# A change to a kernel

A Trainium2 kernel in Tile. Each change is traced through the code before it is run; then its result is given, and at the end why.

## The inputs

From the reference program:

~~~python
kernel_name = 'mk_cond_resid_d1_seqx_r2_c37050'
_drawn_inputs = setup_inputs
def setup_inputs(seed: int=0):
    np.random.seed(seed)
    _w = jnp.asarray
    def _rec_inputs():
        import jax
        import jax.numpy as jnp
        _rk = jax.random.key(seed)
        x = 7.22e-05 + 1 * jax.random.normal(jax.random.fold_in(_rk, 1), (8, 512, 1024), jnp.float32)
        _lenS = 512 - jax.random.randint(jax.random.fold_in(_rk, 7), (8,), 0, max(1, 512 // 4) + 1, jnp.int32)
        _lenS2 = 512 - jax.random.randint(jax.random.fold_in(_rk, 8), (8,), 0, max(1, 512 // 4) + 1, jnp.int32)
        cond_2048 = jax.random.bernoulli(jax.random.fold_in(_rk, 11), 0.5063, (8, 1024)).astype(jnp.float32)
        return (x, cond_2048)
    x, cond_2048 = _rec_inputs()
    def _L0_cond_setup():
        import jax, jax.numpy as jnp
        import numpy as np
        NH = 8
        NEG = -1e+30
        key = jax.random.key(seed)
        k1, k2, k3, k4 = jax.random.split(key, 4)
        B, D, T = (4, 512, 1024)
        x = jax.random.normal(k1, (B, D, T), dtype=jnp.float32)
        mask = jax.random.randint(k2, (B, T), 0, 2).astype(jnp.float32)
        lim = float(np.sqrt(6.0 / (D + D)))
        Wq = jax.random.uniform(k3, (D, D), dtype=jnp.float32, minval=-lim, maxval=lim)
        Wo = jax.random.uniform(k4, (D, D), dtype=jnp.float32, minval=-lim, maxval=lim)
        return {'x': x, 'mask': mask, 'Wq': Wq, 'Wo': Wo}
    _L0_cond_all = _L0_cond_setup()
    _L0_cond_in = {k: v for k, v in _L0_cond_all.items() if k in ('Wq', 'Wo')}
    del _L0_cond_all
    return {'x': x, 'cond_2048': cond_2048, 'L0_cond_Wq': _L0_cond_in['Wq'], 'L0_cond_Wo': _L0_cond_in['Wo']}
def setup_inputs(seed=0):
    import zlib
    import numpy as np
    out = dict(_drawn_inputs(seed))
    spreads = {}
    factors = {}
    for name, (base, spread) in spreads.items():
        noise = np.random.default_rng([zlib.crc32(name.encode()), seed]).standard_normal(out[name].shape)
        drawn = base * np.exp(spread * noise) if base else spread * noise
        out[name] = jnp.asarray(drawn.astype(out[name].dtype))
    for name, factor in factors.items():
        out[name] = (out[name] * factor).astype(out[name].dtype)
    return out
~~~

## The kernel

This version passes the check below. Parts that the changes do not touch are left out, as marked.

~~~python
import math
from collections import defaultdict, deque
from contextlib import ExitStack
import concourse.bass as bass
import concourse.tile as tile
from concourse import mybir
from concourse.masks import make_identity
from concourse._compat import with_exitstack
F32 = mybir.dt.float32
I32 = mybir.dt.int32
BF16 = mybir.dt.bfloat16
AF = mybir.ActivationFunctionType
ALU = mybir.AluOpType
AX = mybir.AxisListType
PSUM = bass.MemoryType.PSUM
DRAM = bass.MemoryType.DRAM
NH = 8
NEG = -1e30
BIG = 3.0e38
Q = 32
SHORT = 536
LONG = 576
TINY = 1e-26
@with_exitstack
def attention_of_all_tokens(ctx, tc, x, mask, out, ident, wqT, woT):
    nc = tc.nc
    B, D, T = x.shape
    P = 128
    DK = D // NH
    SCALE = 1.0 / math.sqrt(DK)
    ND = D // P
    NT = T // P
    NB = 512
    NN = T // NB
    G = NB // P
    A = P // Q
    sb = ctx.enter_context(tc.tile_pool(name="gsb", bufs=2))
    ps = ctx.enter_context(tc.tile_pool(name="gps", bufs=2, space=PSUM))
    dr = ctx.enter_context(tc.tile_pool(name="gdr", bufs=2, space=DRAM))
    def bank(name):
        return ps.tile([P, NB], F32, tag="t", name=name, bufs=4)
    xs, cqs, ncs, npens = {}, {}, {}, {}
    def load_batch(b):
        xs[b] = []
        for c in range(ND):
            xt = sb.tile([P, T], F32, tag="x", name=f"x_{b}_{c}", bufs=ND)
            nc.sync.dma_start(xt, x[b, c * P : (c + 1) * P, :])
            xs[b].append(xt)
    def load_mask(b):
        cq = sb.tile([P, NT], F32, tag="cq", name=f"cq_{b}")
        with nc.allow_non_contiguous_dma(reason="a column of the mask"):
            nc.sync.dma_start(cq, mask[b].rearrange("(t p) -> p t", p=P))
        n = sb.tile([P, NB], F32, tag="nc", name=f"nc_{b}")
# ... lines 54 to 59 left out
        npen = sb.tile([P, T], F32, tag="npen", name=f"npen_{b}")
# ... lines 61 to 64 left out
    def prep_tasks(b, pr):
        nm = f"{b}_{pr}"
        qT = sb.tile([P, T], F32, tag="qT", name=f"qT_{nm}", bufs=1)
        def project(n):
# ... lines 69 to 81 left out
            for h in range(2):
                rows = slice(h * DK, (h + 1) * DK)
                q2 = sb.tile([P, T], F32, tag="q2", name=f"q2_{nm}_{h}", bufs=3)
# ... lines 85 to 87 left out
                k2 = sb.tile([P, NB], F32, tag="k2", name=f"k2_{nm}_{h}", bufs=3)
                nc.gpsimd.tensor_tensor(k2, q2[:, 0:NB], ncs[b], ALU.mult)
                q2s[b, pr, h], k2s[b, pr, h] = q2, k2
        def values():
            v = sb.tile([P, T], F32, tag="v", name=f"v_{nm}", bufs=1)
            nc.vector.transpose(
                v.rearrange("p (j b) -> p b j", j=Q), qT.rearrange("p (b j) -> p b j", j=Q)
            )
            vds[b, pr] = dr.tile([P, T], F32, tag="vd", name=f"vd_{nm}", bufs=3)
            nc.sync.dma_start(vds[b, pr], v)
        return [lambda n=n: project(n) for n in range(NN)] + [values]
    vds = {}
    def spread(b, pr, h):
        if (b, pr) not in vds:
            return
        v4 = sb.tile([P, DK, T // Q], F32, tag="v4", name=f"v4_{b}_{pr}_{h}", bufs=2)
        for a in range(A):
            nc.sync.dma_start(
                v4[a * Q : (a + 1) * Q, :, :].rearrange("i (d j) b -> i d (j b)", d=2),
                vds[b, pr][h * DK : (h + 1) * DK, :].rearrange("(d i) n -> i d n", i=Q),
            )
        v4s[b, pr, h] = v4
    es, rs, sums, ris, tes, rbs, cTs, avs = {}, {}, {}, {}, {}, {}, {}, {}
    def scores(u):
# ... lines 112 to 114 left out
        s = ps.tile([P, T], F32, tag="s", name=f"s_{nm}")
# ... lines 116 to 124 left out
        if c == 0:
            sums[b, pr, h] = sb.tile([P, NT], F32, tag="sum", name=f"sum_{nm}")
            rs[b, pr, h] = sb.tile([P, T // Q, NT, Q], F32, tag="r", name=f"r_{nm}")
        e = sb.tile([P, T], F32, tag="e", name=f"e_{nm}", bufs=3)
        least = sb.tile([P, 1], F32, tag="least", name=f"least_{nm}", bufs=4)
# ... lines 130 to 136 left out
    def turn(u):
        b, pr, h, c = u
        nc.vector.transpose(
            rs[b, pr, h][:, :, c, :], es.pop(u).rearrange("p (b j) -> p b j", j=Q)
        )
    def invert(head):
        ris[head] = sb.tile([P, NT], F32, tag="ri", name="ri_%d_%d_%d" % head)
        nc.vector.reciprocal(ris[head], sums.pop(head))
    def shares(head):
# ... lines 146 to 148 left out
        pt = bank(f"pr_{nm}")
        nc.tensor.transpose(pt[:NT, :P], ri, ident)
        rt = sb.tile([NT, P], F32, tag="rt", name=f"rt_{nm}")
        nc.scalar.copy(rt, pt[:NT, :P])
        row = dr.tile([NT, P], F32, tag="row", name=f"row_{nm}")
        nc.sync.dma_start(row, rt)
        if h == 0:
            rbs[b, pr] = sb.tile([P, T], F32, tag="rb", name=f"rb_{nm}", bufs=1)
# ... lines 157 to 160 left out
    def attend(head, part):
# ... lines 162 to 166 left out
        av = avs[head]
# ... lines 168 to 180 left out
        rows = slice(h * DK, (h + 1) * DK)
        if h == 0:
            tes[b, pr] = [
                sb.tile([P, NT, A, Q], F32, tag=f"te{m}", name=f"te{m}_{nm}", bufs=1)
                for m in range(2)
            ]
            cTs[b, pr] = [
                sb.tile([P, NB], F32, tag="cT", name=f"cT_{nm}_{n}", bufs=10) for n in range(NN)
# ... lines 189 to 208 left out
    def output(b, ec, n):
        nm = f"{b}_{ec}_{n}"
        cols = slice(n * NB, (n + 1) * NB)
        xr = sb.tile([P, NB], F32, tag="xr", name=f"xr_{nm}")
# ... lines 213 to 222 left out
        o = sb.tile([P, NB], F32, tag="o", name=f"o_{nm}")
# ... lines 224 to 226 left out
    order = [(b, pr) for b in range(B) for pr in range(ND)]
    heads = [(b, pr, h) for b, pr in order for h in range(2)]
    preps, outs = deque(), deque()
    with tc.manual_schedule():
# ... lines 231 to 236 left out
        last = None
        for i in range(len(heads) + 1):
            head = heads[i] if i < len(heads) else None
            before = heads[i - 1] if i else None
            if head:
# ... lines 242 to 246 left out
                elif pr == ND - 2 and b + 1 < B:
                    load_batch(b + 1)
                    load_mask(b + 1)
            for s in range(NT // 2):
                for c in (2 * s, 2 * s + 1):
                    if head:
                        scores((*head, c))
                    if last:
                        turn(last)
                        if last[3] == NT - 1:
                            invert(last[:3])
                    last = (*head, c) if head else None
                if s in (1, 2) and before:
                    attend(before, s - 1)
                    if s == 2 and order.index(before[:2]) + 1 < len(order):
                        spread(*order[order.index(before[:2]) + 1], before[2])
                if s in (0, 3):
                    if preps:
# ... lines 265 to 271 left out
def attention_of_kept_tokens(ctx, tc, x, mask, wq, wo, out, ident, wqT, woT, verdict, flag):
    nc = tc.nc
    B, D, T = x.shape
    P = 128
    DK = D // NH
    SCALE = 1.0 / math.sqrt(DK)
    ND = D // P
    NT = T // P
    NB = 512
    NN = T // NB
    A = P // Q
    NQ = 4
    G16 = D // Q
    TQ = T // A
    KQ = TQ // Q
    XB = 4
    GB = 6
    OB = 4
    WARM = 5
    NC = -(-LONG // P)
    LAST = NC - 1
    LP = LAST * P
    W = NC * P
    WQ = LP + DK
    R = LP + Q
    assert LP < SHORT <= LP + Q and LONG == LP + DK and DK == P // 2
    NK = KH = END = 0
    sizes, places, slots = [], [], []
    heads = [slice(h * DK, (h + 1) * DK) for h in range(2)]
    def fit_to(n):
        nonlocal NK, KH, END
        NK, KH, END = n, n // 2, n - LP
        assert 0 < END <= Q
        sizes[:] = [P] * LAST + [Q]
        places[:] = [slice(Q + c * P, Q + (c + 1) * P) for c in range(LAST)] + [slice(0, Q)]
        slots[:] = [slice(c * P, (c + 1) * P) for c in range(LAST)] + [slice(NK - Q, NK)]
    sb = ctx.enter_context(tc.tile_pool(name="fsb", bufs=2))
    ps = ctx.enter_context(tc.tile_pool(name="fps", bufs=2, space=PSUM))
    dr = ctx.enter_context(tc.tile_pool(name="fdr", bufs=2, space=DRAM))
    keep = ctx.enter_context(tc.tile_pool(name="keep", bufs=1))
    within = keep.tile([P, Q], F32, name="within")
    key = keep.tile([P, NC], F32, name="key")
    kept = keep.tile([P, B], F32, name="kept")
    origin = keep.tile([P, NT], I32, name="origin")
    block_origin = keep.tile([P, B, KQ], I32, name="block_origin")
    pads = keep.tile([P, B, NC], F32, name="pads")
    pens = keep.tile([P, B, NC], F32, name="pens")
    blanks = keep.tile([P, B, NC], F32, name="blanks")
    low = keep.tile([P, 2, LAST], F32, name="low")
    lowest = keep.tile([P, Q], F32, name="lowest")
    sums = [keep.tile([P, 2, NC], F32, name=f"sums_{i}") for i in range(2)]
    ris = [keep.tile([P, Q], F32, name=f"ris_{i}") for i in range(2)]
    turned = keep.tile([B * A, KQ, B * A], F32, name="turned")
    tick = keep.tile([1, 1], F32, name="tick")
    mark_of = keep.tile([1, 1], F32, name="mark_of")
    seen = {}
    ranks = dr.tile([B * A, TQ], F32, name="ranks", bufs=1)
    first_ranks = dr.tile([A, TQ], F32, name="first_ranks", bufs=1)
    rows_of_x = [dr.tile([T + 1, D], F32, name=f"xd_{b}", bufs=1) for b in range(B)]
    def bank(name, tag="t"):
        return ps.tile([P, NB], F32, tag=tag, name=name, bufs=2)
    weights = {}
    xs, xbars, xins, xcs, searches = {}, {}, {}, {}, {}
    stores = [[], []]
    homes_of_x = [keep.tile([P, G16, TQ], F32, name=f"x_{i}") for i in range(XB)]
    for b in range(B):
        xs[b] = homes_of_x[b % XB]
    def by_quarter(t, a):
        return t.rearrange("(g f) (a n) -> a f g n", f=Q, a=A)[a]
    def load_half(b, r):
        cols = slice(r * TQ // 2, (r + 1) * TQ // 2)
        for a in range(A):
            nc.sync.dma_start(
                xs[b][a * Q : (a + 1) * Q, :, cols], by_quarter(x[b], a)[:, :, cols]
            )
    def turn(b, i):
        n = TQ // NQ
        xt = sb.tile([P, n // Q, D], F32, tag="xt", name=f"xt_{b}_{i}", bufs=2)
        nc.vector.transpose(
            xt.rearrange("p k (g f) -> p k g f", f=Q),
            xs[b][:, :, i * n : (i + 1) * n].rearrange("p g (k t) -> p k g t", t=Q),
        )
        def store():
            to = rows_of_x[b][:T, :].rearrange("(p k) c -> p k c", p=P)
            nc.sync.dma_start(to[:, i * n // Q : (i + 1) * n // Q, :], xt)
        stores[1].append(store)
    first = homes_of_x[XB - 1].rearrange("p (d r) n -> p d (r n)", d=ND)
    def load_first():
        for r in range(2):
            cols = slice(r * T // 2, (r + 1) * T // 2)
            for d in range(ND):
                nc.sync.dma_start(first[:, d, cols], x[0, d * P : (d + 1) * P, cols])
    def turn_first():
        for a in range(A):
            tag, bufs = ("e", 4) if a > 1 else ("xt", 2)
            xt = sb.tile([P, 2, D], F32, tag=tag, name=f"xt_0_{a}", bufs=bufs)
            for r in range(2):
                pt = bank(f"x_{a}_{r}", ("t", "av")[r])
                at = a * TQ + r * P
                for d in range(ND):
                    nc.tensor.transpose(
                        pt[:, d * P : (d + 1) * P], first[:, d, at : at + P], ident
                    )
                (nc.scalar.copy, nc.vector.tensor_copy)[r](xt[:, r, :], pt)
                nc.sync.dma_start(rows_of_x[0][at : at + P, :], xt[:, r, :])
    def add_first(d):
        if d == 0:
            xbars[0] = sb.tile([P, ND], F32, tag="xbar", name="xbar_0")
        nc.vector.tensor_reduce(xbars[0][:, d : d + 1], first[:, d, :], axis=AX.X, op=ALU.add)
    def end_rows(b):
        nc.gpsimd.dma_start(rows_of_x[b][T : T + 1, :], seen["zero"])
    def add_features(b, i):
        if i == 0:
            xbars[b] = sb.tile([P, G16], F32, tag="xbar", name=f"xbar_{b}")
        cols = slice(i * ND, (i + 1) * ND)
        nc.vector.tensor_reduce(xbars[b][:, cols], xs[b][:, cols, :], axis=AX.X, op=ALU.add)
    def place_ranks(b):
        rank = sb.tile([P, T], F32, tag="rank", name=f"rank_{b}", bufs=1)
        found = sb.tile([P, NC], F32, tag="found", name=f"found_{b}")
        if b:
            source = sb.tile([P, NC], I32, tag="source", name=f"source_{b}")
        else:
            source = keep.tile([P, NC], I32, name="source_0")
        searches[b] = rank, found, source
    def load_ranks(b, queue=None):
        place_ranks(b)
        of = ranks[b * A : (b + 1) * A, :] if b else first_ranks
        (queue or nc.sync).dma_start(
            searches[b][0], of.rearrange("a n -> (a n)").partition_broadcast(P)
        )
    def search(b, i, by_sign=False):
        rank, found, source = searches[b]
        junk = sb.tile([P, T], BF16, tag="junk", name=f"junk_{b}_{i}", bufs=1)
        col = slice(i, i + 1)
        n = T - i * P
        if by_sign:
# ... lines 408 to 423 left out
    def hold(at):
        if at:
            pair, c = at
            e = es[pair, c]
            nc.gpsimd.tensor_copy(tick, e[0:1, 0, 0, 0:1] if c < LAST else e[0:1, 0, 0:1])
    def gather(b, i, at=None):
# ... lines 430 to 433 left out
        xin = sb.tile([P, D], F32, tag="xin", name=f"xin_{b}_{i}", bufs=NC)
# ... lines 435 to 441 left out
    def place_tokens(b):
        if b not in xcs:
            xcs[b] = sb.tile([P, ND, NK + 1], F32, tag="xc", name=f"xc_{b}", bufs=2)
# ... lines 445 to 449 left out
        pt = bank(f"xc_{b}_{i}", tag)
# ... lines 451 to 460 left out
    def put_mean(b):
        place_tokens(b)
        if b == 0:
            nc.vector.tensor_scalar(xcs[b][:, :, NK], xbars[0], 1.0 / T, None, ALU.mult)
            return
        pm = bank(f"mean_{b}")
        for q in range(A):
            nc.tensor.matmul(
                pm[q * Q : (q + 1) * Q, :ND], within, xbars[b][:, q::A], start=True, stop=True
            )
        nc.vector.tensor_scalar(xcs[b][:, :, NK], pm[:, :ND], 1.0 / T, None, ALU.mult)
    qTs, qms, vs, tops, biases, shares = {}, {}, {}, {}, {}, {}
    def project(pair, hf, late=False):
        b, pr = pair
        nm = f"{b}_{pr}"
        if hf == 0:
            qTs[pair] = sb.tile([P, WQ], F32, tag="qT", name=f"qT_{nm}", bufs=2)
# ... lines 478 to 491 left out
    def copy_queries(pair, hf, pq):
        qT, nm = qTs[pair], "%d_%d" % pair
        note(nc.scalar.copy(qT[:, hf * KH : (hf + 1) * KH], pq[:, :KH]))
        if hf == 1:
            nc.scalar.copy(
                qT[:, NK:WQ], pq[:, KH - (WQ - NK) : KH]
            )
            qms[pair] = sb.tile([P, 1], F32, tag="qm", name=f"qm_{nm}", bufs=4)
            nc.vector.tensor_copy(qms[pair], pq[:, KH : KH + 1])
    pqs, ended = {}, {}
    def sweep(pair, k):
        b, pr = pair
        nm = f"{b}_{pr}"
        if k == 0:
            qTs[pair] = sb.tile([P, WQ], F32, tag="qT", name=f"qT_{nm}", bufs=2)
            pqs[pair] = [bank(f"pq_{nm}_{hf}") for hf in range(2)]
        for d in range(ND):
            for r in range(2):
# ... lines 510 to 512 left out
                for h in range(2):
# ... lines 514 to 521 left out
                    if k == 1 and ended:
                        tc.add_manual_dep(mm.ins, ended.pop("by"), behind, reason="other row tiles' banks")
        if k:
            finish_queries(pair, pqs.pop(pair))
    def finish_queries(pair, pq):
        qT = qTs[pair]
        for hf in range(2):
            note(nc.scalar.copy(qT[:, hf * KH : (hf + 1) * KH], pq[hf][:, :KH]))
        nc.scalar.copy(
            qT[:, NK:WQ], pq[1][:, KH - (WQ - NK) : KH]
        )
        qms[pair] = sb.tile([P, 1], F32, tag="qm", name="qm_%d_%d" % pair, bufs=4)
        nc.vector.tensor_copy(qms[pair], pq[1][:, KH : KH + 1])
    def turn_values(pair, by=None):
        nm = "%d_%d" % pair
        qT = qTs[pair]
        v = vs[pair] = sb.tile([P, NC, P], F32, tag="v", name=f"v_{nm}", bufs=2)
# ... lines 539 to 553 left out
    def square(pair):
        sq = sb.tile([P, NC, P], F32, tag="sq", name="sq_%d_%d" % pair, bufs=1)
        nc.scalar.activation(sq, vs[pair], AF.Square)
        return sq
    def top_of(pair, sq):
        nm = "%d_%d" % pair
        lengths = sb.tile([P, 2 * NC], F32, tag="len", name=f"len_{nm}")
        nc.vector.tensor_reduce(
            lengths,
            sq.rearrange("p c (h d) -> p (c h) d", h=2),
            axis=AX.X,
            op=ALU.add,
        )
        tops[pair] = sb.tile([P, 1], F32, tag="top", name=f"top_{nm}")
        nc.vector.tensor_reduce(tops[pair], lengths, axis=AX.X, op=ALU.max)
    def bias_of(pair, first=False):
# ... lines 570 to 573 left out
        else:
            pt = ps.tile([P, 2, NB], F32, tag="s", name=f"top_{nm}")
        top = tops.pop(pair)
        m = sb.tile([P, 1], F32, tag="m", name=f"m_{nm}")
# ... lines 578 to 592 left out
        biases[pair] = sb.tile([P, NC], F32, tag="bias", name=f"bias_{nm}")
        nc.vector.tensor_scalar(biases[pair], pens[:, b, :], m, None, ALU.add)
    def blank_share(pair):
        b, pr = pair
        nm = f"{b}_{pr}"
        share = sb.tile([P, NC], F32, tag="share", name=f"share_{nm}")
        nc.scalar.activation(share, biases[pair], AF.Exp)
        nc.vector.tensor_tensor(share, share, blanks[:, b, :], ALU.mult)
        nc.vector.tensor_tensor(share, pads[:, b, :], share, ALU.subtract)
        shares[pair] = share
# ... lines 603 to 605 left out
    def note(read):
        reader[0] = reader[0] or read.ins.name
    raw, latest = {}, {}
    def products(pair, c):
        qT, nm = qTs[pair], "%d_%d_%d" % (*pair, c)
        if c < LAST:
            s = [ps.tile([P, 2, NB], F32, tag="s", name=f"s_{nm}_{h}") for h in range(2)]
# ... lines 613 to 625 left out
        else:
            s = ps.tile([P, 2, NB], F32, tag="s", name=f"s_{nm}")
# ... lines 628 to 638 left out
    def scores(pair, c):
        if (pair, c) not in raw:
            products(pair, c)
        of = raw.pop((pair, c))
        nm = "%d_%d_%d" % (*pair, c)
        acc = sums[pair[1] % 2]
        if c < LAST:
            e = sb.tile([P, 2, 2, KH], F32, tag="e", name=f"e_{nm}", bufs=4)
        else:
            e = sb.tile([P, 2, KH], F32, tag="el", name=f"el_{nm}")
# ... lines 649 to 660 left out
    def weigh(pair, c, cross):
# ... lines 662 to 666 left out
        for r in range(2):
            rows = slice(r * DK, (r + 1) * DK)
            hf = r ^ cross
            for h in range(2):
# ... lines 671 to 677 left out
                if reader[1]:
                    tc.add_manual_dep(mm.ins, reader[1], behind, reason="other row tiles' banks")
                    reader[1] = None
    def weigh_behind(pair, before, c):
        cross = c in (2, 4)
        if c == 0 and not before:
            return
        reader[1], reader[0] = reader[0] or (c != 1 and pair and latest["by"]), None
        if c == 0:
            weigh(before, LAST - 1, cross)
            weigh(before, LAST, cross)
            return
        if c > 1:
            weigh(pair, c - 2, cross)
        weigh(pair, c - 1, cross)
    def place_contexts(pair):
        cTs[pair] = sb.tile([P, NK], F32, tag="cT", name="cT_%d_%d" % pair, bufs=2 * ND - 1)
        return cTs[pair]
    def end_values(pair):
        cT = place_contexts(pair)
        for hf, av in enumerate(avs.pop(pair)):
            read = nc.scalar.copy(cT[:, hf * KH : (hf + 1) * KH], av[:, :KH])
        ended["by"] = read.ins.name
    def end_values_last(pair):
        cT = place_contexts(pair)
        for hf, av in enumerate(avs.pop(pair)):
            cols = slice(hf * KH, (hf + 1) * KH)
            nc.vector.tensor_tensor(cT[:, cols], av[:, :KH], plain[pair][:, cols], ALU.mult)
        nc.vector.tensor_copy(cT[:, NK - 1 : NK], qms.pop(pair))
    def spread(pair, inv):
        rb = sb.tile([P, W], F32, tag="rb", name="rb_%d_%d" % pair)
        rbs[pair] = rb.rearrange("p (c a j) -> p a c j", a=A, j=Q)
        plain[pair] = rb
        for at, n in ((0, LAST), (LAST, 1)):
# ... lines 712 to 722 left out
    def inverses(pair):
        b, pr = pair
        acc, ri = sums[pr % 2], ris[pr % 2]
        nc.vector.tensor_tensor(
            acc, acc, shares.pop(pair).unsqueeze(1).to_broadcast([P, 2, NC]), ALU.add
        )
        inv = ri[:, : 2 * NC].rearrange("p (h c) -> p h c", h=2)
        nc.vector.tensor_scalar(inv[:, :, :LAST], acc[:, :, :LAST], TINY, None, ALU.max)
        nc.vector.reciprocal(inv[:, :, :LAST], inv[:, :, :LAST])
        nc.vector.tensor_copy(inv[:, :, LAST], acc[:, :, LAST])
        return inv
    def keep_lowest(pair):
        acc = sums[pair[1] % 2]
        nc.vector.tensor_tensor(low, low, acc[:, :, :LAST], ALU.min)
    def invert(pair):
# ... lines 738 to 740 left out
        rt = sb.tile([P, Q], F32, tag="rt", name=f"rt_{b}_{pr}")
        nc.vector.transpose(rt, ri)
        keep_lowest(pair)
        row = dr.tile([P, Q], F32, tag="row", name=f"row_{b}_{pr}")
        nc.sync.dma_start(row, rt)
        rb = sb.tile([P, A, NC * Q], F32, tag="rb", name=f"rb_{b}_{pr}")
        for h in range(2):
            part = row.rearrange("(a q) j -> a (q j)", a=A)[:, h * NC * Q : (h + 1) * NC * Q]
            nc.sync.dma_start(rb[h * DK : (h + 1) * DK], part.partition_broadcast(DK))
        rbs[pair] = rb.rearrange("p a (c j) -> p a c j", j=Q)
    def sum_last(pair):
        rb = rbs[pair]
        end = rb[:, 0, LAST, :]
        nc.vector.tensor_tensor(end, end, rb[:, A // 2, LAST, :], ALU.add)
        nc.vector.tensor_tensor(lowest, lowest, end, ALU.min)
        nc.vector.tensor_scalar(end, end, TINY, None, ALU.max)
        nc.vector.reciprocal(end, end)
    def contexts(pair):
        sum_last(pair)
        cT, rb = cTs[pair], rbs.pop(pair)
        full = cT[:, :LP].rearrange("p (c a j) -> p a c j", a=A, j=Q)
        nc.vector.tensor_tensor(full, full, rb[:, :, :LAST, :], ALU.mult)
        nc.vector.tensor_tensor(cT[:, LP:], cT[:, LP:], rb[:, 0, LAST, :END], ALU.mult)
        nc.vector.tensor_copy(cT[:, NK - 1 : NK], qms.pop(pair))
    ods, gs = {}, {}
    def place_outputs(b):
        if b not in ods:
            ods[b] = dr.tile([R, D], F32, tag="od", name=f"od_{b}")
        return ods[b]
    def output(b, i, ahead=False):
        n = sizes[i]
        parts = P // n
        w = D // parts
        po = bank(f"po_{b}_{i}")
        for pr in range(ND):
            for j in range(parts):
                nc.tensor.matmul(
                    po[j * n : (j + 1) * n, :w],
# ... lines 779 to 784 left out
        oc = sb.tile([P, D], F32, tag="oc", name=f"oc_{b}_{i}", bufs=OB)
        made = nc.scalar.copy(oc[:, :w], po[:, :w])
        if not ahead:
            note(made)
        nc.gpsimd.dma_start(od[places[i], :].rearrange("n (j w) -> j n w", j=parts), oc[:, :w])
    partials = {}
    def begin_output(b, i, tag="t"):
        n = sizes[i]
        parts = P // n
        w = D // parts
        if tag == "t":
            po = bank(f"pa_{b}_{i}")
        else:
            po = ps.tile([P, 2, NB], F32, tag=tag, name=f"pa_{b}_{i}")[:, 0, :]
        for pr in range(ND - 1):
            for j in range(parts):
                nc.tensor.matmul(
                    po[j * n : (j + 1) * n, :w],
                    cTs[b, pr][:, slots[i]],
                    woT[:, pr, j * w : (j + 1) * w],
                    start=(pr == 0),
                    stop=(pr == ND - 2),
                )
        pa = sb.tile([P, D], F32, tag="xin", name=f"pa_{b}_{i}", bufs=NC)
        note(nc.scalar.copy(pa[:, :w], po[:, :w]))
        partials[i] = pa
    def end_output(b, i, tag):
        n = sizes[i]
        parts = P // n
        w = D // parts
        od = place_outputs(b)
        po = bank(f"po_{b}_{i}", tag)
        for j in range(parts):
            nc.tensor.matmul(
                po[j * n : (j + 1) * n, :w],
                cTs[b, ND - 1][:, slots[i]],
                woT[:, ND - 1, j * w : (j + 1) * w],
                start=True,
                stop=True,
            )
        oc = sb.tile([P, D], F32, tag="oc", name=f"oc_{b}_{i}", bufs=OB)
        nc.vector.tensor_tensor(oc[:, :w], po[:, :w], partials[i][:, :w], ALU.add)
        nc.sync.dma_start(od[places[i], :].rearrange("n (j w) -> j n w", j=parts), oc[:, :w])
    def place_blocks():
        for a in range(A):
            nc.vector.tensor_copy(
                block_origin[a * Q : (a + 1) * Q, :, :],
                turned.rearrange("t k (b a) -> t b k a", a=A)[:, :, :, a],
            )
        by_chunk = turned[:, :, (B - 1) * A : B * A].rearrange("t (h k) a -> t k a h", h=2)
        for k in range(A):
            nc.vector.tensor_copy(
                origin[k * Q : (k + 1) * Q, :].rearrange("t (a h) -> t a h", h=2),
                by_chunk[:, k, :, :],
            )
    def fetch(b, i, at):
        hold(at)
        g = sb.tile([P, D], F32, tag="g", name=f"g_{b}_{i}", bufs=GB)
        nc.gpsimd.indirect_dma_start(
            out=g,
            out_offset=None,
            in_=ods[b],
            in_offset=bass.IndirectOffsetOnAxis(ap=block_origin[:, b, i : i + 1], axis=0),
        )
        gs[b, i] = g
    def finish_block(b, i):
        whole = sb.tile([P, G16, Q], F32, tag="whole", name=f"whole_{b}_{i}", bufs=2)
        nc.vector.transpose(whole, gs.pop((b, i)).rearrange("p (g f) -> p g f", f=Q))
        part = xs[b][:, :, i * Q : (i + 1) * Q]
        nc.gpsimd.tensor_tensor(part, whole, part, ALU.add)
        n = KQ // 2
        if (i + 1) % n == 0:
            cols = slice((i + 1 - n) * Q, (i + 1) * Q)
            def store():
                for a in range(A):
                    nc.sync.dma_start(
                        by_quarter(out[b], a)[:, :, cols], xs[b][a * Q : (a + 1) * Q, :, cols]
                    )
            stores[0].append(store)
    def load_last():
        xs[B] = homes_of_x[B % XB].rearrange("p (d r) n -> p d (r n)", d=ND)
        for d in range(ND):
            nc.sync.dma_start(xs[B][:, d, :], x[B - 1, d * P : (d + 1) * P, :])
    def fetch_last(b, of):
        for i in of:
            tag, bufs = ("xin", NC) if i < NT - GB else ("g", GB)
            g = sb.tile([P, D], F32, tag=tag, name=f"g_{b}_{i}", bufs=bufs)
            rows = min(R, Q + (i // 2 + 1) * TQ)
            nc.gpsimd.indirect_dma_start(
                out=g,
                out_offset=None,
                in_=ods[b][:rows, :],
                in_offset=bass.IndirectOffsetOnAxis(ap=origin[:, i : i + 1], axis=0),
            )
            gs[b, i] = g
    def finish_tokens(b, i):
        xr = xs[B][:, :, i * P : (i + 1) * P]
        pt = bank(f"o_{b}_{i}", ("t", "av")[i % 2])
        for d in range(ND):
            cols = slice(d * P, (d + 1) * P)
            nc.tensor.transpose(pt[:, cols], gs[b, i][:, cols], ident)
        nc.vector.tensor_tensor(xr, pt.rearrange("p (d t) -> p d t", d=ND), xr, ALU.add)
        if i in (3, 5, 7):
            cols = slice((0 if i == 3 else i - 1) * P, (i + 1) * P)
            nc.sync.dma_start(
                out[b, :, cols].rearrange("(d p) t -> p d t", p=P), xs[B][:, :, cols]
            )
    def issue_stores():
        for store in stores[1]:
            store()
        stores[1] = stores[0]
        stores[0] = []
    pairs = [(b, pr) for b in range(B) for pr in range(ND)]
    def place_row(nm, e):
        weights[nm, e] = sb.tile([P, D], F32, tag="g", name=f"{nm}_{e}", bufs=GB)
    def load_row(w, nm, e):
        if (nm, e) not in weights:
            place_row(nm, e)
        nc.sync.dma_start(weights[nm, e], w[e * P : (e + 1) * P, :])
    def load_wo():
        for e in range(ND):
            load_row(wo, "wo", e)
    def turn_weights(wT, nm, d):
        pt = bank(f"{nm}_t{d}")
        for e in range(ND):
            nc.tensor.transpose(
                pt[:, e * P : (e + 1) * P], weights[nm, e][:, d * P : (d + 1) * P], ident
            )
        note(nc.scalar.copy(wT[:, d, :], pt))
    def turn_row(wT, nm, e):
        pt = bank(f"{nm}_r{e}")
        for d in range(ND):
            cols = slice(d * P, (d + 1) * P)
            nc.tensor.transpose(pt[:, cols], weights[nm, e][:, cols], ident)
        note(nc.scalar.copy(wT[:, :, e * P : (e + 1) * P], pt.rearrange("p (d f) -> p d f", d=ND)))
    def early():
        BA = B * A
        mrow = keep.tile([BA, TQ], F32, name="mrow")
        nc.sync.dma_start(mrow, mask.rearrange("b (a n) -> (b a) n", a=A))
        load_first()
        make_identity(nc, ident)
        ones = keep.tile([BA, P], F32, name="ones")
        nc.gpsimd.memset(ones, 1.0)
        upto = sb.tile([P, 3, TQ], F32, tag="e", name="upto", bufs=4)
        order = upto[:, 2, :]
        plainly = sb.tile([P, 2, TQ], F32, tag="g", name="plainly", bufs=GB)
        at = keep.tile([P, 2], F32, name="at")
        at_first = keep.tile([P, 2], F32, name="at_first")
        fold = keep.tile([P, 1], F32, name="fold")
        before = keep.tile([BA, B, A], F32, name="before")
        same = keep.tile([BA, B], F32, name="same")
        def count(t, pattern, mult):
            nc.gpsimd.iota(
                t,
                pattern=pattern,
                base=0,
                channel_multiplier=mult,
                allow_small_or_imprecise_dtypes=True,
            )
        def where(t, src, pattern, op, base, mult):
            nc.gpsimd.affine_select(
                t, src, pattern=pattern, compare_op=op, fill=0.0, base=base, channel_multiplier=mult
            )
        count(order, [[1, TQ]], 0)
        count(at_first, [[P, 2]], 1)
        count(at, [[A, 2]], KQ)
        for k in range(A):
            nc.gpsimd.memset(fold[k * Q : (k + 1) * Q, :], float(k * (1 - KQ * Q)))
        where(same, ones[:, :B], [[-A, B]], ALU.is_ge, 0, 1)
        where(same, same, [[A, B]], ALU.is_ge, A - 1, -1)
        nc.gpsimd.tensor_copy(before, same.unsqueeze(2).to_broadcast([BA, B, A]))
        where(before, before, [[A, B], [1, A]], ALU.is_gt, 0, -1)
        count(key, [[P, NC]], 1)
        for ri in ris:
            nc.gpsimd.memset(ri, 1.0)
        for h in range(2):
            nc.vector.tensor_scalar(
                plainly[:, h, :], order, at_first[:, h : h + 1], None, ALU.is_ge
            )
        totals = keep.tile([BA, 2], F32, name="totals")
        spread = sb.tile([BA, 3, TQ], F32, tag="e", name="spread", bufs=4)
        odd = spread[:, 2, :]
        nc.vector.tensor_reduce(totals[:, 0:1], mrow, axis=AX.X, op=ALU.add)
        nc.vector.tensor_tensor(odd, mrow, mrow, ALU.mult)
        nc.vector.tensor_tensor(odd, odd, mrow, ALU.not_equal)
        nc.vector.tensor_reduce(totals[:, 1:2], odd, axis=AX.X, op=ALU.add)
        nc.vector.tensor_copy(spread[:, 0:2, :], totals.unsqueeze(2).to_broadcast([BA, 2, TQ]))
        nc.vector.tensor_scalar(at, at, fold, None, ALU.add)
        for h in range(2):
            nc.vector.tensor_scalar(upto[:, h, :], order, at[:, h : h + 1], None, ALU.is_ge)
        pt = bank("mcol_t")
# ... lines 976 to 979 left out
        mcol = keep.tile([P, 2 * BA], F32, name="mcol")
        nc.scalar.copy(mcol, pt[:, : 2 * BA])
        def rank_rows(nm, n, by, tag="t"):
# ... lines 983 to 1000 left out
        first_rank = keep.tile([A, TQ], F32, name="first_rank_row")
# ... lines 1002 to 1008 left out
        most = keep.tile([P, 2], F32, name="most")
        nc.vector.tensor_scalar(most[:, 1:2], pk[:, B : B + 1], float(T), None, ALU.mult)
        nc.vector.tensor_scalar(key[DK:P, LAST:NC], key[DK:P, LAST:NC], float(-DK), None, ALU.add)
        seen["between"] = keep.tile([P, NC], F32, name="between")
        nc.vector.tensor_scalar(seen["between"], key, 0.5, None, ALU.add)
        nc.vector.tensor_reduce(most[:, 0:1], kept, axis=AX.X, op=ALU.max)
        nc.vector.tensor_tensor(most[:, 0:1], most[:, 0:1], most[:, 1:2], ALU.add)
        nc.vector.tensor_scalar(verdict, most[:, 0:1], float(2 * T), None, ALU.min)
        nc.vector.tensor_reduce(
            within, ident.rearrange("p (a f) -> p f a", a=A), axis=AX.X, op=ALU.add
        )
        seen["zero"] = sb.tile([1, D], F32, tag="oc", name="zero", bufs=OB)
        nc.gpsimd.memset(seen["zero"], 0.0)
        end_rows(0)
        turn_first()
        pr = rank_rows("rank_t", BA, upto)
        rank = keep.tile([BA, TQ], F32, name="rank_row")
        nc.scalar.copy(rank, pr[:BA, :TQ])
        nc.scalar.copy(
            rank[:A, :].rearrange("p (t k) -> p k t", k=KQ),
            first_rank.rearrange("p (k t) -> p k t", k=KQ),
        )
        nc.gpsimd.dma_start(ranks, rank)
        seen["mrow"], seen["rank"] = mrow, rank
        for e in range(2):
            load_row(wq, "wq", e)
# ... lines 1035 to 1037 left out
        for b in range(B):
            nc.vector.tensor_scalar(pads[:, b, :], key, kept[:, b : b + 1], None, ALU.is_ge)
        nc.vector.tensor_scalar(pens, pads, NEG, None, ALU.mult)
        for i in range(NC):
            if i < ND:
                add_first(i)
            search(0, i, True)
        warm(WARM)
        turn_row(wqT, "wq", 0)
    def mark(nm, copy=None):
        pt = bank(f"mark_{nm}")
        nc.tensor.matmul(
            pt[heads[0], 0:1], ident[heads[0], heads[0]], ident[heads[0], 0:1], start=True, stop=True
        )
        note((copy or nc.vector.tensor_copy)(mark_of, pt[0:1, 0:1]))
    def warm(n, w=4):
        pt = bank("warm")[:, : w * P].rearrange("p (d f) -> p d f", d=w)
        for i in range(n):
            nc.tensor.matmul(
                pt, ident, ident.unsqueeze(1).to_broadcast([P, w, P]), start=True, stop=True
            )
    def count_blanks():
        for c in range(LAST):
            nc.vector.tensor_scalar(blanks[:, :, c], kept, -1.0, float(NK), ALU.mult, ALU.add)
        nc.vector.tensor_scalar(
            blanks[:DK, :, LAST], kept[:DK, :], -1.0, float(KH), ALU.mult, ALU.add
        )
        nc.vector.tensor_scalar(blanks[:DK, :, LAST], blanks[:DK, :, LAST], 0.0, None, ALU.max)
        nc.vector.tensor_scalar(
            blanks[DK:P, :, LAST], kept[DK:P, :], -1.0, float(NK), ALU.mult, ALU.add
        )
        nc.vector.tensor_scalar(
            blanks[DK:P, :, LAST], blanks[DK:P, :, LAST], float(KH), None, ALU.min
        )
    def place_all():
        mrow, rank = seen["mrow"], seen["rank"]
        homes = sb.tile([B * A, 2, TQ], F32, tag="oc", name="homes", bufs=OB)
        home, wrap = homes[:, 0, :], homes[:, 1, :]
        seen["home"] = home
        nc.vector.tensor_scalar(home, rank, float(-NK), None, ALU.add)
        nc.vector.tensor_tensor(
            home.rearrange("p (t k) -> p t k", k=KQ),
            home.rearrange("p (t k) -> p t k", k=KQ),
            mrow.rearrange("p (k t) -> p t k", k=KQ),
            ALU.mult,
        )
        nc.vector.tensor_scalar(home, home, float(NK - 1 + Q), None, ALU.add)
        nc.vector.tensor_scalar(wrap, home, float(R), float(-NK), ALU.is_ge, ALU.mult)
        nc.vector.tensor_tensor(home, home, wrap, ALU.add)
    def turn_places():
        nc.vector.transpose(turned, seen["home"].rearrange("p (t k) -> p k t", k=KQ))
    def plan():
        todo = defaultdict(list)
        held = {}
        def put(b, pr, c, task, *args, rank=0):
            todo[b, pr, c].append((rank, task, args))
        def squares(pair):
            held[pair] = square(pair)
        for p, (b, pr) in enumerate(pairs[:-1]):
            ahead = pairs[p + 1]
            if p:
                put(b, pr, 1, sweep, ahead, 1, rank=5)
            put(b, pr, 2, turn_values, ahead, rank=5)
            early = pr in (1, 2) or not b and pr < 3
            put(b, pr, 2 if early else 3, squares, ahead, rank=7.9 if early else 5)
            put(b, pr, 3, lambda pair: top_of(pair, held.pop(pair)), ahead, rank=0 if early else 7.9)
            put(b, pr, 4, bias_of, ahead, rank=-1 if 0 < b < B - 1 else 6.4)
            put(b, pr, 4, blank_share, ahead, rank=6.5)
        for n in range(1, B):
            b = n - 2
            if n == 1:
# ... lines 1109 to 1113 left out
                turned = [(0, 2, 2), (0, 2, 2), (0, 2, 3), (0, 2, 4), (0, 2, 4)]
            else:
                put(b, 1, 3, load_ranks, n)
                put(b, 2, 0, load_half, n, 0)
# ... lines 1118 to 1127 left out
            def rank_in(slot):
                return 4 if slot[2] == 1 else 8
            for i in range(NQ):
                put(*turns[i], turn, n, i, rank=rank_in(turns[i]))
                put(*feats[i], add_features, n, i, rank=rank_in(feats[i]))
            for i in range(NC):
                put(*finds[i], search, n, i, rank=rank_in(finds[i]))
                put(*takes[i], gather, n, i, (takes[i][:2], takes[i][2]), rank=2)
                by = nc.scalar.copy if turned[i] == (0, 2, 3) else None
                put(*turned[i], collect, n, i, "t", by, rank=5.5 if i in (0, 2) else 6.5)
            put(*mean, put_mean, n, rank=5.5)
        for b in range(B - 1):
            nxt = b + 1
            if b < B - 2:
# ... lines 1142 to 1150 left out
                ends = [(nxt + 1, *at) for at in ends]
            else:
                put(nxt, 0, 4, output, b, 0, rank=6)
                put(nxt, 1, 2, output, b, LAST, rank=6)
                put(nxt, 1, 3, output, b, 1, rank=6)
                put(nxt, 1, 4, output, b, 2, rank=6)
                put(nxt, 1, 4, output, b, 3, rank=6.2)
                slots = [(2, 0), (2, 1), (2, 2), (2, 2), (2, 3), (2, 3), (2, 4), (2, 4)]
                ends = [(2, 3), (2, 4), (2, 4), (3, 1), (3, 1), (3, 1), (3, 2), (3, 2)]
                slots = [(nxt, *at) for at in slots]
                ends = [(nxt, *at) for at in ends]
            for i in range(NT):
                put(*slots[i], fetch, b, i, (slots[i][:2], slots[i][2]), rank=3)
            for i, at in enumerate(ends):
                put(*at, finish_block, b, i, rank=8)
        last = B - 1
        put(last, 1, 3, load_last)
        for i, j in enumerate((0, 1, LAST)):
            put(last, 3, 2 + i, begin_output, last, j, rank=7)
        for d in range(ND):
            put(0, 3, 3 + d // 2, turn_weights, woT, "wo", d, rank=7)
        for at in ((0, 0), (0, 1), (last, 0)):
            put(*at, 3, mark, "%d_%d" % at, nc.scalar.copy if at == (0, 1) else None, rank=6)
        put(0, 2, 1, load_wo)
        for r in range(2):
            put(1, r, 1, load_half, 0, r, rank=8)
        for e in (2, 3):
            put(0, 0, e - 1, turn_row, wqT, "wq", e, rank=4)
        put(0, 1, 0, place_all, rank=8)
        put(0, 1, 0, turn_places, rank=8.1)
        put(0, 2, 0, place_blocks, rank=8)
        return todo
    def late(n):
# ... lines 1184 to 1192 left out
        for e in range(2, ND):
            place_row("wq", e)
        nc.gpsimd.tensor_copy(weights["wq", 2][:, 0:1], xins[0][LAST - 1][:, 0:1])
        for e in range(2, ND):
            load_row(wq, "wq", e)
# ... lines 1198 to 1200 left out
        copies = (nc.scalar.copy, nc.vector.tensor_copy)
        warm(3)
        for i in range(NC):
            collect(0, i, ("t", "av")[i % 2], copies[i % 2])
            if i < 2:
                warm(1, 2)
            if i * P + sizes[i] >= KH > i * P:
                project(pairs[0], 0)
        put_mean(0)
# ... lines 1210 to 1221 left out
        inv = None
        for p, pair in enumerate(pairs):
            b, pr = pair
            before = pairs[p - 1] if p else None
            final = p + 1 == len(pairs)
            for c in range(NC):
                scores(pair, c)
                if c == 0 and before and not final:
                    sweep(pairs[p + 1], 0)
                tasks = sorted(todo[b, pr, c], key=lambda t: t[0])
                for rank, task, args in tasks:
                    if rank < 0:
                        task(*args)
                weigh_behind(pair, before, c)
                if c == 0 and before:
                    end_values(before)
                    if final:
                        inv = inverses(before)
                    else:
                        invert(before)
                for rank, task, args in tasks:
# ... lines 1243 to 1258 left out
                issue_stores()
        last = pairs[-1]
        weigh_behind(None, last, 0)
        inv = inverses(last)
        spread(last, inv)
        begin_output(B - 1, LAST - 1, "s")
        issue_stores()
        issue_stores()
        sum_last(last)
        end_values_last(last)
        for j, i in enumerate((LAST, 0, 1)):
            end_output(B - 1, i, ("t", "av")[j % 2])
        fetch_last(B - 1, range(2))
        begin_output(B - 1, LAST - 2, "s")
        for j, i in enumerate((LAST - 1, LAST - 2)):
            end_output(B - 1, i, ("av", "t")[j])
        fetch_last(B - 1, range(2, NT))
        warm(2)
        keep_lowest(last)
        worst = sb.tile([P, 2], F32, tag="worst", name="worst")
        nc.vector.tensor_reduce(
            worst[:, 0:1], low.rearrange("p h c -> p (h c)"), axis=AX.X, op=ALU.min
        )
        nc.vector.tensor_reduce(worst[:, 1:2], lowest, axis=AX.X, op=ALU.min)
        nc.vector.tensor_tensor(worst[:, 0:1], worst[:, 0:1], worst[:, 1:2], ALU.min)
        pt = bank("worst_t")
        nc.tensor.transpose(pt[:1, :P], worst[:, 0:1], ident)
        one = sb.tile([1, 1], F32, tag="one", name="one")
        nc.vector.tensor_reduce(one, pt[:1, :P], axis=AX.X, op=ALU.min)
        nc.vector.tensor_scalar(one, one, TINY, None, ALU.is_lt)
        nc.vector.tensor_copy(flag, one)
        for i in range(NT):
            finish_tokens(B - 1, i)
            if i < NT - 1:
                warm(1, 2)
    return early, late
@with_exitstack
def turn_all_weights(ctx, tc, weights, ident):
    nc = tc.nc
    P, ND, D = weights[0][1].shape
    sb = ctx.enter_context(tc.tile_pool(name="wsb", bufs=2 * ND))
    ps = ctx.enter_context(tc.tile_pool(name="wps", bufs=2, space=PSUM))
    for k, (w, wT) in enumerate(weights):
        rows = []
        for e in range(ND):
            t = sb.tile([P, D], F32, tag="w", name=f"w_{k}_{e}")
            nc.sync.dma_start(t, w[e * P : (e + 1) * P, :])
            rows.append(t)
        for d in range(ND):
            pt = ps.tile([P, D], F32, tag="wt", name=f"wt_{k}_{d}")
            for e in range(ND):
                nc.tensor.transpose(
                    pt[:, e * P : (e + 1) * P], rows[e][:, d * P : (d + 1) * P], ident
                )
            nc.scalar.copy(wT[:, d, :], pt)
# ... lines 1314 to 1322 left out
):
    nc = tc.nc
    B, D, T = x.shape
    P = 128
    ND = D // P
    const = ctx.enter_context(tc.tile_pool(name="const", bufs=1))
    ident = const.tile([P, P], F32, name="ident")
    wqT = const.tile([P, ND, D], F32, name="wqT")
    woT = const.tile([P, ND, D], F32, name="woT")
    verdict = const.tile([P, 1], I32, name="verdict")
    flag = const.tile([1, 1], I32, name="flag")
# ... lines 1334 to 1347 left out
_INS = ['x', 'cond_2048', 'L0_cond_Wq', 'L0_cond_Wo']
_OUTS = [((8, 512, 1024), 'float32')]
def kernel(**inputs):
# ... lines 1351 to 1357 left out
    for name in _INS:
        a = _np.ascontiguousarray(inputs[name])
        arrays[f"in_{name}_dram"] = a
        args.append(nc.dram_tensor(f"in_{name}_dram", a.shape, _mybir.dt.from_np(a.dtype), kind="ExternalInput").ap())
    for i, (shape, dtype) in enumerate(_OUTS):
        dt = _mybir.dt.from_np(_np.dtype(dtype))
        args.append(nc.dram_tensor(f"out_{i}_dram", shape, dt, kind="ExternalOutput").ap())
# ... lines 1365 to 1370 left out
~~~

## The check

Each version is built for the chip and then run in the instruction-level simulator with its race detector on. The run must end, and the outputs must be finite and agree with the reference within bounds. A version can fail by a data race, a semaphore race, a deadlock, NaN or inf, wrong values, a read of memory that it has not written, or a refusal by the build. The simulator fills memory that was never written with NaN and refuses most reads of bytes that still belong to an earlier tile. Tile gives a tile its slot at its first write; tiles of one tag take their slots in the order in which the code first writes them, while other ready work may be reordered; a deadlock over slots is found when the kernel is built.

## Change 1, to the kernel above

~~~diff
--- before.py
+++ after.py
@@ -326,6 +326,7 @@
     mark_of = keep.tile([1, 1], F32, name="mark_of")
     seen = {}
     ranks = dr.tile([B * A, TQ], F32, name="ranks", bufs=1)
+    last_homes = dr.tile([1, TQ], F32, name="last_homes", bufs=1)
     first_ranks = dr.tile([A, TQ], F32, name="first_ranks", bufs=1)
     rows_of_x = [dr.tile([T + 1, D], F32, name=f"xd_{b}", bufs=1) for b in range(B)]
     def bank(name, tag="t"):
@@ -825,6 +826,50 @@
         oc = sb.tile([P, D], F32, tag="oc", name=f"oc_{b}_{i}", bufs=OB)
         nc.vector.tensor_tensor(oc[:, :w], po[:, :w], partials[i][:, :w], ALU.add)
         nc.sync.dma_start(od[places[i], :].rearrange("n (j w) -> j n w", j=parts), oc[:, :w])
+        ocs[i] = oc
+    ocs, chosen = {}, {}
+    def load_homes():
+        seen["homes"] = sb.tile([P, TQ], F32, tag="rank", name="last_homes", bufs=1)
+        nc.sync.dma_start(
+            seen["homes"], last_homes.rearrange("a n -> (a n)").partition_broadcast(P)
+        )
+    def choose(i):
+        free = homes_of_x[(B - 1) % XB].rearrange("p g n -> p (g n)")
+        chosen[i] = free[:, i * TQ : (i + 1) * TQ]
+        n = sizes[i]
+        for a in range(P // n):
+            rows = slice(a * n, (a + 1) * n)
+            nc.vector.tensor_scalar(
+                chosen[i][rows, :].rearrange("p (k t) -> p k t", k=KQ),
+                seen["homes"][rows, :].rearrange("p (t k) -> p k t", k=KQ),
+                key[rows, i % LAST : i % LAST + 1],
+                float(-a * n if i == LAST else Q),
+                ALU.subtract,
+                ALU.is_equal,
+            )
+    def deal_quarter(b, ds):
+        xr = xs[B][:, ds, T - TQ :]
+        pt = bank(f"dealt_{ds.start}", ("t", "av")[ds.start % 4 // 2])
+        order = (LAST, 0, 1, LAST - 1, LAST - 2)
+        for d in range(ds.start, ds.stop):
+            at = pt[:, (d - ds.start) * TQ : (d - ds.start + 1) * TQ]
+            for i in order:
+                n = sizes[i]
+                rows = slice(d * n, (d + 1) * n) if i == LAST else slice(0, P)
+                cols = slice(0, P) if i == LAST else slice(d * P, (d + 1) * P)
+                nc.tensor.matmul(
+                    at,
+                    ocs[i][rows, cols],
+                    chosen[i][rows, :],
+                    start=(i == order[0]),
+                    stop=(i == order[-1]),
+                )
+        nc.vector.tensor_tensor(xr, pt.rearrange("p (d t) -> p d t", t=TQ), xr, ALU.add)
+    def store_quarter(b, a):
+        cols = slice(a * TQ, (a + 1) * TQ)
+        nc.sync.dma_start(
+            out[b, :, cols].rearrange("(d p) t -> p d t", p=P), xs[B][:, :, cols]
+        )
     def place_blocks():
         for a in range(A):
             nc.vector.tensor_copy(
@@ -884,11 +929,8 @@
             cols = slice(d * P, (d + 1) * P)
             nc.tensor.transpose(pt[:, cols], gs[b, i][:, cols], ident)
         nc.vector.tensor_tensor(xr, pt.rearrange("p (d t) -> p d t", d=ND), xr, ALU.add)
-        if i in (3, 5, 7):
-            cols = slice((0 if i == 3 else i - 1) * P, (i + 1) * P)
-            nc.sync.dma_start(
-                out[b, :, cols].rearrange("(d p) t -> p d t", p=P), xs[B][:, :, cols]
-            )
+        if i % 2:
+            store_quarter(b, i // 2)
     def issue_stores():
         for store in stores[1]:
             store()
@@ -1086,6 +1128,7 @@
         nc.vector.tensor_tensor(home, home, wrap, ALU.add)
     def turn_places():
         nc.vector.transpose(turned, seen["home"].rearrange("p (t k) -> p k t", k=KQ))
+        nc.sync.dma_start(last_homes, seen["home"][B * A - 1 : B * A, :])
     def plan():
         todo = defaultdict(list)
         held = {}
@@ -1165,6 +1208,9 @@
                 put(*at, finish_block, b, i, rank=8)
         last = B - 1
         put(last, 1, 3, load_last)
+        put(last, 1, 0, load_homes)
+        for i, at in enumerate(((2, 3), (2, 4), (3, 0), (3, 1), (3, 2))):
+            put(last, *at, choose, i, rank=9)
         for i, j in enumerate((0, 1, LAST)):
             put(last, 3, 2 + i, begin_output, last, j, rank=7)
         for d in range(ND):
@@ -1272,8 +1318,8 @@
         begin_output(B - 1, LAST - 2, "s")
         for j, i in enumerate((LAST - 1, LAST - 2)):
             end_output(B - 1, i, ("av", "t")[j])
-        fetch_last(B - 1, range(2, NT))
-        warm(2)
+        fetch_last(B - 1, range(2, NT - 2))
+        deal_quarter(B - 1, slice(0, 2))
         keep_lowest(last)
         worst = sb.tile([P, 2], F32, tag="worst", name="worst")
         nc.vector.tensor_reduce(
@@ -1287,10 +1333,10 @@
         nc.vector.tensor_reduce(one, pt[:1, :P], axis=AX.X, op=ALU.min)
         nc.vector.tensor_scalar(one, one, TINY, None, ALU.is_lt)
         nc.vector.tensor_copy(flag, one)
-        for i in range(NT):
+        deal_quarter(B - 1, slice(2, ND))
+        store_quarter(B - 1, A - 1)
+        for i in range(NT - 2):
             finish_tokens(B - 1, i)
-            if i < NT - 1:
-                warm(1, 2)
     return early, late
 @with_exitstack
 def turn_all_weights(ctx, tc, weights, ident):
~~~

### Trace

1. The hunks, in the diff's order.
 - `last_homes`, a new DRAM tile [1, TQ] in `dr`, bufs=1.
 - `ocs[i] = oc` in `end_output` keeps a handle on a tile of tag "oc", bufs=OB.
 - `load_homes`: an SBUF tile [P, TQ] of tag "rank", bufs=1, filled by a broadcast DMA.
 - `choose`: five comparison masks [P, 256] written into `homes_of_x[(B - 1) % XB]`.
 - `deal_quarter`: matmuls of `ocs[i]` with `chosen[i]` into a bank of tag "t" or "av", then a vector add into `xs[B]`.
 - `store_quarter`: the output DMA, now per quarter; `finish_tokens` calls it for odd i.
 - `turn_places` gains a DMA of one row of `home` to DRAM.
 - `plan` gains one `load_homes` and five `choose` tasks.
 - The tail drops the last two fetches, the last two `finish_tokens` and the warm matmuls, and calls `deal_quarter` twice.

2. Constants. B=8, D=512, T=1024, so TQ=256, KQ=8, ND=4, NT=8, NC=5, LAST=4, LP=512, R=544, OB=4, GB=6, XB=4. `fit_to` asserts END at most 32, so NK can be SHORT=536. `sizes` is [128]*4+[32].

3. Does `last_homes` hold the right row? `seen["home"][B * A - 1 : B * A, :]` is row 31, batch 7, quarter 3, tokens 768 to 1023. `place_all` writes it before `turn_places` reads it. Its order is (t k): position t*8+k is token k*32+t, as the product with `mrow` in view "p (k t) -> p t k" shows. `xs[B][:, ds, T - TQ :]` is the same quarter. `home` sits in an "oc" tile, whose release now also waits for this DMA. That DMA waits on nothing later, so this use closes.

4. The tag "rank" with one slot. Batch 7's rank tile is placed through `put(b, 1, 3, load_ranks, n)` with b=5. The exact slots of its searches lie in `plan`'s omitted lines. Its gathers and mean must precede batch 7's projections, so the searches come before (7,1,0), where `load_homes` runs. [P, 256] fits within the tag's [P, 1024], so there is no growth. The SBUF name "last_homes" equals the DRAM tile's name, in another pool; `begin_output` likewise gives one name to a PSUM tile and an SBUF tile, and two pools keep them as two tiles.

5. Is the memory under `chosen` free? (B-1)%XB=3, so it is the home of x for batches 3 and 7. Batch 7's turns must finish before its tokens are gathered, and its features before its mean. `load_last` uses `homes_of_x[8 % 4]`, index 0. No `finish_block` runs for b=7, since the loop is `range(B - 1)`. Five masks take 1280 of 4096 words. It is one kept tile, so its accesses are tracked.

6. Mask values. For i=0, `key` column 0 is p, and home - p == 32 picks home = 32+slot, which matches `places[0]` starting at row Q. For i=3, column 3 is 384+p and slot 384+p is home 416+p. For i=4, column 4%4=0 is p, and in row group a the target is -32a, so home = p-32a, a row from 0 to 31, matching `places[4]`. A masked token has home 567, which is at least 544, and minus 536 gives 31, slot 535, the mean column. The output view (k t) receives token order. The row groups start at 0, 32, 64 and 96, the same for every operand. Both homes and key are written before. The values are right.

7. Matmul operands. For i=4, `end_output` stored feature block j in rows 32j to 32j+31, columns 0:128, and `deal_quarter` takes rows d*32 with `cols` 0:128. For i=0 it takes all rows and columns d*128. `at` is 256 columns; two fill the 512-column bank. Each group closes before the next begins, so `start` for d=1 clearing the bank's bits does no harm to d=0. The K=32 matmul and the K=128 matmuls share a bank. The Trainium skill's page on PSUM warns of writes from different row tiles of one tiling mode to one bank; whether a 32-row matmul followed by a full-array one counts is not said there, so this remains an uncertain secondary risk.

8. How many "oc" tiles are alive at once? `sb.tile([P, D], F32, tag="oc", name=f"oc_{b}_{i}", bufs=OB)` has OB = 4, and no hunk changes it. The tail calls, by hand:
 - `enumerate((LAST, 0, 1))`: oc_7_4, oc_7_0, oc_7_1, three slots.
 - `enumerate((LAST - 1, LAST - 2))`: oc_7_3 takes the fourth slot; oc_7_2 needs a fifth.
 Before the change the only reader of oc_7_4 was its DMA to `od`, which released it. Now it is read by `deal_quarter(B - 1, slice(0, 2))` and again by `deal_quarter(B - 1, slice(2, ND))`, both written after `end_output` for i=2.

9. Could oc_7_4 be released before oc_7_2's first write? Its release needs the i=4 matmuls of d=0, 1, 2 and 3. TensorE starts and completes matmuls in program order, as the Trainium skill's PSUM page states. The order for d=0 is (4, 0, 1, 3, 2): the fifth matmul reads `ocs[2]`. The i=4 matmul of d=1 comes after it, in the same bank and tile `dealt_0`. So the release of oc_7_4 waits for the d=0 matmul on `ocs[2]`, which waits for `nc.vector.tensor_tensor(oc[:, :w], po[:, :w], partials[i][:, :w], ALU.add)` of oc_7_2, which waits for a slot.

10. Could another slot serve? oc_7_0, oc_7_1 and oc_7_3 each have readers in d=1 to d=3 as well, behind the same matmul. Older "oc" tiles, from `output` and `place_all`, free their slots, but four slots in all are then filled by the four live tiles. Reordering independent ready work would have to pull matmuls for all four d ahead of d=0's last one, across the shared bank and across both `deal_quarter` calls. Two TensorE instructions on one bank of a tile keep queue order, so within `dealt_0` that cannot happen.

11. The rest of the tail. The fetches for i=2 to 5 use tags "xin" (i<2) and "g" (i≥2), four of six "g" slots. `store_quarter` for a=0, 1 and 2 comes at i=1, 3 and 5, and for a=3 after both deals, so all 1024 columns are stored. PSUM tags "t" and "av" have two slots each and each use is evacuated. Removing `warm` removes no wait. Nothing fails here.

12. Weighing. The masks, the home row and the feature blocks are correct, and the row-tile question is only possible. The slot shortage does not depend on data: five tiles of tag "oc" must be live together in four slots, and the fifth's first write waits on readers that wait on it. The forecast is a cycle over slots found at the build, a deadlock.

Verdict before the run: it deadlocks (chance of passing: 6 in 100).

### Result

The version deadlocked.

~~~text
DeadlockException: Deadlock detected!
Tile oc_7_3_8707 (needed by I-8708, InstTensorTensor from kernel.py::827) is waiting for a slot of tag 'oc' of pool 'fsb' (bufs=4); all of that tag's slots are held by oc_7_0_8683, oc_7_1_8688, oc_7_4_8678, zero_186.
If the tiles on a line above must be live at the same time, raise bufs= for their tag or give some of them another tag.
  line 1411, in kernel: with _tile.TileContext(nc) as tc:
~~~

## Trying a fix

Steps 8 to 10 found the shortage, one tile late: with zero_186 in the fourth slot, oc_7_3 already waits behind oc_7_4, oc_7_0 and oc_7_1. The five kept results need homes outside tag "oc"; words 1280 to 3839 beside the masks supply them without more SBUF.

~~~diff
--- before.py
+++ after.py
@@ -824,5 +824,6 @@
                 stop=True,
             )
-        oc = sb.tile([P, D], F32, tag="oc", name=f"oc_{b}_{i}", bufs=OB)
+        free = homes_of_x[(B - 1) % XB].rearrange("p g n -> p (g n)")
+        oc = free[:, NC * TQ + i * D : NC * TQ + (i + 1) * D]
         nc.vector.tensor_tensor(oc[:, :w], po[:, :w], partials[i][:, :w], ALU.add)
         nc.sync.dma_start(od[places[i], :].rearrange("n (j w) -> j n w", j=parts), oc[:, :w])
~~~

The five tail results no longer ask for an "oc" slot, so neither zero_186 nor the deal's matmuls can block them. Masks end at word 1280 and results at 3840 of 4096, without overlap or growth. Batch 7's turns and sums have likely left that home by then. The build stopped early, so faults in the 32-row matmuls, notably at partition 96, in the masks or in the home row may still show; the recounted values make a pass likely. Chance of passing: 80 in 100.

The patched version failed with a data race.

~~~text
PsumBankConflict: PSUM bank conflict (core 0): PE WRITE(dealt_0_8726) and the earlier PE WRITE(dealt_0_8726) both use PSUM bank 1, partitions 0-31, and nothing orders them: the earlier instruction is PE instruction #4597 and engine PE is only synchronized with PE instructions through #4596. PSUM collision: two Tensor Engine matmuls from different row tiles (stationary operands at SBUF partitions 0 and 32, tiling mode 32x128) write the same PSUM bank quadrant (partitions 0-127 and 0-127) without ordering. The PE array runs different row tiles of one tiling mode concurrently; on trn2 this is NRT error 1004 (PSUM_COLLISION) at 4 or more fp32 columns per matmul and silently wrong sums at 1-2 columns. Order the two with a semaphore wait, or put them on different banks. (neuron-cc's scheduler fences such pairs, in a pass concourse does not run; Tile serializes the accesses to each PSUM bank.)
[cut]
~~~

### A second try, on top of the first

The run shows the slot deadlock gone; a second fault that it hid now appears. The message names two PE writes of dealt_0_8726 in PSUM bank 1, with stationary operands at partitions 0 and 32, tiling mode 32x128. Those are the i == LAST matmuls of d=0 and d=1: `rows` is d * 32 to (d + 1) * 32, and `pt` holds both values of d in one bank. The Trainium skill's PSUM page warns of such pairs; trace step 7 had it as a secondary risk, though for a 32-row matmul beside a full-array one. The second call repeats the slip with partitions 64 and 96. The repair must keep different row tiles of one tiling mode off one bank, or order them. One bank per feature block does it, since reuse of a slot waits for the vector read of its previous tile.

~~~diff
--- before.py
+++ after.py
@@ -850,9 +850,8 @@
             )
     def deal_quarter(b, ds):
-        xr = xs[B][:, ds, T - TQ :]
-        pt = bank(f"dealt_{ds.start}", ("t", "av")[ds.start % 4 // 2])
         order = (LAST, 0, 1, LAST - 1, LAST - 2)
         for d in range(ds.start, ds.stop):
-            at = pt[:, (d - ds.start) * TQ : (d - ds.start + 1) * TQ]
+            xr = xs[B][:, d, T - TQ :]
+            at = bank(f"dealt_{d}", ("t", "av")[d % 2])[:, :TQ]
             for i in order:
                 n = sizes[i]
@@ -866,5 +865,5 @@
                     stop=(i == order[-1]),
                 )
-        nc.vector.tensor_tensor(xr, pt.rearrange("p (d t) -> p d t", t=TQ), xr, ALU.add)
+            nc.vector.tensor_tensor(xr, at, xr, ALU.add)
     def store_quarter(b, a):
         cols = slice(a * TQ, (a + 1) * TQ)
~~~

Each bank now sees one 32-row tile per use, at partition 0, 32, 64 or 96; d=0 and d=2 share tag "t", d=1 and d=3 tag "av", and any slot is handed on only after its vector add. No space is added. The remaining risks are a 32-row matmul at partition 32 or above followed by full-array ones in its bank, which are of another tiling mode, and values not yet compared. Neither outweighs the recount. Chance of passing: 80 in 100.

The patched version passed the check.

The run confirms that one bank per feature block clears the PSUM conflict and that the outputs agree with the reference; the patched version was not run on a chip. It cures both faults and keeps all that the change set out to do. It gives up sharing a bank: four bank uses and four vector adds stand where two of each stood. The first try's placing of batch 7's turns and sums rested on left-out lines, as its "likely" says.

## Why change 1 failed

The deciding rule for the build is that a tile keeps its slot at least until its last reader; as the check says, a deadlock over slots is found when the kernel is built. In the kernel before the change, the DMA into `od` was the last reader of each output tile of tag "oc" in the tail, so no matmul behind a later write held a slot. Why `seen["zero"]` still holds one is not printed: only `end_rows(0)` is shown, and likely a left-out call reads it too. Without it the five live tiles would still exceed four slots.

The second fault has its own rule, from the Trainium skill's PSUM page: two TensorE writes from different row tiles of one tiling mode may not access one bank and quadrant at the same time, and software has to order them or put them on different banks. Tile adds only queue order there. Before the change no `deal_quarter` existed, so these pairs did not either.

On a chip. The build stops while the instructions are being ordered, so no program exists and nothing reaches a chip.

The trace in hindsight. The forecast of a deadlock was right, and steps 8 and 9 decided it: the kept tiles have readers behind a write that needs a slot. Step 8 is false in "oc_7_3 takes the fourth slot": `zero` holds that slot. Steps 9 and 12 make the fifth tile's write the one that waits; it was that of the fourth, oc_7_3. Step 10 is false in "filled by the four live tiles": they were three plus `zero`. Step 4 rested partly on left-out lines of `plan`. Step 7 looked at a 32-row matmul beside a full-array one and missed the pair that failed, the 32-row matmuls of two values of d in one bank. The patched version still puts a 32-row matmul before full-array ones in each bank, and the check passes it. Its pass also bears out the values that steps 3 and 6 derived.

To carry over. When a change gives tiles of a rotating tag a later reader, count all of them that are live before the first release, together with any long-lived tile under the same tag such as `zero`, against bufs. When its matmuls take part of the rows, compare the start partitions of all that write one bank with only queue order between them.
